# A change to a kernel

A Trainium2 kernel in Tile for eight cores. Each change is traced through the code before it is run; then its result is given, and at the end why.

## The inputs

From the reference program:

~~~python
kernel_name = 'mk_xattn_seq_d1_seqx_r4_00811d'
~~~

The reference program's inputs, by name, type and shape, before any split over the cores:

~~~text
x: bfloat16 [4, 512, 256]
ctx_1024: bfloat16 [4, 512, 256]
L0_xattn_ln_q_g: bfloat16 [256]
L0_xattn_ln_q_b: bfloat16 [256]
L0_xattn_ln_k_g: bfloat16 [256]
L0_xattn_ln_k_b: bfloat16 [256]
L0_xattn_ln_v_g: bfloat16 [256]
L0_xattn_ln_v_b: bfloat16 [256]
L0_xattn_w_q: bfloat16 [256, 256]
L0_xattn_w_k: bfloat16 [256, 256]
L0_xattn_w_v: bfloat16 [256, 256]
L0_xattn_w_fc: bfloat16 [256, 256]
L0_xattn_b_fc: bfloat16 [256]
~~~

## The kernel

This version passes the check below.

~~~python
from contextlib import ExitStack
from concourse import bass, mybir
from concourse.libnrt import (
    PhysicalAddress,
    get_dma_mask_from_physical,
    logical_to_physical_core_id,
)
from concourse.masks import make_identity
ACT = mybir.ActivationFunctionType
ALU = mybir.AluOpType
AX = mybir.AxisListType
BF = mybir.dt.bfloat16
F32 = mybir.dt.float32
ENG = mybir.EngineType
EPS = 1e-5
def input_shard_spec():
    return {
        "x": (("core_a", "core_b"), "hbm", None),
        "ctx_1024": (("core_a", "core_b"), None, None),
    }
def kernel(tc, ins, outs):
    nc = tc.nc
    out = outs[0]
    P = "L0_xattn_"
    xf = ins["x"][:].rearrange("b s d -> (b s) d").rearrange("(t p) d -> p t d", t=2)
    cf = ins["ctx_1024"][:].rearrange("b s d -> (b s) d").rearrange("(t p) d -> p t d", t=4)
    ov = out[:].rearrange("b s d -> (b s) d").rearrange("(r t p) d -> t p r d", r=8, t=2)
    with (
        tc.sbuf_pool(name="sb", bufs=1) as sb,
        tc.tile_pool(name="pp", bufs=16) as pp,
        tc.psum_pool(name="psA", bufs=2) as psA,
        tc.psum_pool(name="psM", bufs=2) as psM,
        tc.manual_schedule(engines={ENG.PE, ENG.Activation, ENG.DVE, ENG.Pool}),
    ):
        stack = ExitStack()
        gath = [sb.tile([128, 8, 256], BF, name=f"gath{t}") for t in range(2)]
        cc_cm = tc.collective(replica_groups=[list(range(8))], shared_outs=[g[:] for g in gath], sems=2)
        xx = sb.tile([128, 2, 256], BF, name="xx")
        cx = [sb.tile([128, 2, 256], BF, name=f"cx{t}") for t in range(2)]
        W = {n: sb.tile([128, 2, 256], BF, name=n) for n in ("w_q", "w_k", "w_v", "w_fc")}
        NG = 5
        gbq = sb.tile([4, 128], BF, name="gbq")
        gbk = sb.tile([2, 128], BF, name="gbk")
        gbv = sb.tile([4, 128], BF, name="gbv")
        bfc = sb.tile([128, 256], BF, name="bfc")
        def wload(n):
            nc.sync.dma_start(out=W[n][:], in_=ins[P + n][:].rearrange("(t p) d -> p t d", p=128))
        nc.sync.dma_start(out=xx[:], in_=xf)
        nc.sync.dma_start(out=cx[0][:], in_=cf[:, 0:2, :])
        wload("w_q")
        wload("w_k")
        nc.sync.dma_start(out=cx[1][:], in_=cf[:, 2:4, :])
        wload("w_v")
        wload("w_fc")
        nc.scalar.preload_act_table_set("natural_log_exp_and_others")
        warm = sb.tile([128, 512], BF, name="warm")
        nc.vector.memset(warm[:], 0.0)
        eps = sb.tile([128, 2], F32, name="eps")
        nc.vector.memset(eps[:, 0:1], EPS)
        nc.vector.memset(eps[:, 1:2], -0.5)
        WT = {}
        for n in ("w_q", "w_k"):
            WT[n] = sb.tile([128, 2, 4, 4, 32], BF, name=n + "T")
            nc.vector.memset(WT[n][:], 0.0)
        for n in ("w_v", "w_fc"):
            WT[n] = sb.tile([128, 2, 256], BF, name=n + "T")
        vaug = [sb.tile([128, 16, 17], BF, name=f"vaug{t}") for t in range(4)]
        for t in range(4):
            nc.vector.memset(vaug[t][:, :, 16:17], 1.0)
        ident = sb.tile([128, 128], BF, name="ident")
        GQ, BQ, GK, GV, BV = range(NG)
        gnames = ("ln_q_g", "ln_q_b", "ln_k_g", "ln_v_g", "ln_v_b")
        gdst = (gbq[0:2, :], gbq[2:4, :], gbk[:], gbv[0:2, :], gbv[2:4, :])
        def gload(i):
            nc.gpsimd.dma_start(out=gdst[i], in_=ins[P + gnames[i]][:].rearrange("(t p) -> t p", p=128))
        for i in range(3):
            gload(i)
        make_identity(nc, ident[:])
        gload(3)
        psH_cm = tc.psum_pool(name="psH", bufs=1)
        psH = psH_cm.__enter__()
        wps = psH.tile([128, 512], F32, tag="wps", name="wps")
        def keep_warm(n, wps):
            for z in range(n):
                nc.tensor.matmul(wps[:], warm[:, 0:128], warm[:], start=True, stop=True)
        keep_warm(6, wps)
        order = [("x", 0), ("c", 0), ("x", 1), ("c", 1), ("c", 2), ("c", 3)]
        idx = {k: i for i, k in enumerate(order)}
        src = {("x", t): xx[:, t, :] for t in range(2)} | {("c", t): cx[t // 2][:, t % 2, :] for t in range(4)}
        nrm = {k: sb.tile([128, 256], BF, name=f"nrm{k[0]}{k[1]}") for k in order}
        st = sb.tile([128, 6, 6], F32, name="st")
        mv = sb.tile([128, 6, 2], F32, name="mv")
        ve = sb.tile([128, 6], F32, name="ve")
        rstd = sb.tile([128, 6], F32, name="rstd")
        def bn(k):
            nc.vector.bn_stats(out=st[:, idx[k], :], in_=src[k])
        def aggr(k):
            nc.vector.bn_aggr(out=mv[:, idx[k], :], in_=st[:, idx[k], :])
        def rs_act(k):
            i = idx[k]
            nc.scalar.activation(ve[:, i : i + 1], mv[:, i, 1:2], ACT.Ln, bias=eps[:, 0:1])
            nc.scalar.activation(rstd[:, i : i + 1], ve[:, i : i + 1], ACT.Exp, scale=-0.5)
        def rs(k):
            i = idx[k]
            nc.gpsimd.tensor_tensor(out=ve[:, i : i + 1], in0=mv[:, i, 1:2], in1=eps[:, 0:1], op=ALU.add)
            nc.gpsimd.tensor_tensor(out=rstd[:, i : i + 1], in0=ve[:, i : i + 1], in1=eps[:, 1:2], op=ALU.pow)
        def norm(k):
            i = idx[k]
            nc.vector.tensor_scalar(
                out=nrm[k][:], in0=src[k], scalar1=mv[:, i, 0:1], scalar2=rstd[:, i : i + 1],
                op0=ALU.subtract, op1=ALU.mult,
            )
        def transp(dst, k):
            for hf in range(2):
                nc.tensor.transpose(dst[:, hf, :], nrm[k][:, hf * 128 : (hf + 1) * 128], ident[:])
        def wtransp(dst, n):
            for hf in range(2):
                for t in range(2):
                    nc.tensor.transpose(
                        dst[:, hf, t * 128 : (t + 1) * 128], W[n][:, t, hf * 128 : (hf + 1) * 128], ident[:]
                    )
        xqT = [sb.tile([128, 2, 128], BF, name=f"xqT{t}") for t in range(2)]
        cT = [sb.tile([128, 2, 128], BF, name=f"cT{t}") for t in range(4)]
        QT = [sb.tile([128, 4, 128], BF, name=f"QT{t}") for t in range(2)]
        KTall = sb.tile([128, 4, 4, 128], BF, name="KT")
        KT = [KTall[:, t] for t in range(4)]
        gsc = sb.tile([128, 2 * NG], F32, name="gsc")
        gsb = sb.tile([128, 2], BF, name="gsb")
        def g(i, hf):
            return gsc[:, 2 * i + hf : 2 * i + hf + 1]
        def proj(dst, wt, rhs):
            for gg in range(4):
                for hf in range(2):
                    nc.tensor.matmul(
                        dst[:, gg, :], wt[:, hf, gg].rearrange("p i c -> p (i c)"), rhs[:, hf, :],
                        start=(hf == 0), stop=(hf == 1),
                    )
        vps, cps, kps = {}, {}, {}
        def v_pe(t):
            vps[t] = psM.tile([128, 256], F32, tag="m", name="vp")
            for hf in range(2):
                nc.tensor.matmul(vps[t][:], cT[t][:, hf, :], WT["w_v"][:, hf, :], start=(hf == 0), stop=(hf == 1))
        def v_out(t):
            nc.vector.tensor_copy(vaug[t][:, :, 0:16], vps[t][:].rearrange("p (h d) -> p h d", h=16))
        def c_pe(t):
            cps[t] = psM.tile([128, 2, 128], BF, tag="m", name="cp")
            transp(cps[t], ("c", t))
        def c_out(t):
            nc.vector.tensor_copy(cT[t][:], cps[t][:])
        def k_pe(t):
            kps[t] = psM.tile([128, 4, 128], F32, tag="m", name="kp")
            proj(kps[t], WT["w_k"], cT[t])
        def k_out(t):
            nc.vector.tensor_copy(KT[t], kps[t][:])
        def xaff(eng, t, xp, hf):
            if eng is nc.scalar:
                eng.activation(xqT[t][:, hf, :], xp, ACT.Identity, bias=g(BQ, hf), scale=g(GQ, hf))
            else:
                eng.tensor_scalar(
                    out=xqT[t][:, hf, :], in0=xp, scalar1=g(GQ, hf), scalar2=g(BQ, hf),
                    op0=ALU.mult, op1=ALU.add,
                )
        pad = "p (g i c) -> p g i c"
        gps = psM.tile([128, 4], BF, tag="m", name="gps")
        nc.tensor.transpose(gps[:], gbq[:], ident[0:4, 0:4])
        wqp = psH.tile([128, 2, 256], BF, name="wqp")
        wkp = [psH.tile([128, 256], BF, name=f"wkp{hf}") for hf in range(2)]
        xp0 = [psA.tile([128, 128], BF, tag="av", name=f"xp{hf}") for hf in range(2)]
        def wk_pe(hf):
            for t in range(2):
                nc.tensor.transpose(
                    wkp[hf][:, t * 128 : (t + 1) * 128], W["w_k"][:, t, hf * 128 : (hf + 1) * 128], ident[:]
                )
        bn(("x", 0))
        aggr(("x", 0))
        rs_act(("x", 0))
        bn(("c", 0))
        aggr(("c", 0))
        rs_act(("c", 0))
        nc.vector.tensor_copy(gsc[:, 0:4], gps[:])
        wtransp(wqp, "w_q")
        wk_pe(0)
        norm(("x", 0))
        nc.scalar.copy(
            WT["w_q"][:, :, :, :, 1:17], wqp[:].rearrange("p t (g i c) -> p t g i c", g=4, i=4)
        )
        bn(("x", 1))
        for hf in range(2):
            nc.tensor.transpose(xp0[hf][:], nrm[("x", 0)][:, hf * 128 : (hf + 1) * 128], ident[:])
        norm(("c", 0))
        aggr(("x", 1))
        rs(("x", 1))
        gload(4)
        wk_pe(1)
        gpk = psM.tile([128, 2], BF, tag="m", name="gpk")
        nc.tensor.transpose(gpk[:], gbk[:], ident[0:2, 0:2])
        cp = psM.tile([128, 2, 128], BF, tag="m", name="cp")
        transp(cp, ("c", 0))
        xaff(nc.vector, 0, xp0[0][:], 0)
        xaff(nc.scalar, 0, xp0[1][:], 1)
        nc.vector.tensor_copy(gsc[:, 4:6], gpk[:])
        nc.vector.tensor_scalar(
            out=WT["w_k"][:, 0, :, :, 1:17], in0=wkp[0][:].rearrange(pad, g=4, i=4),
            scalar1=g(GK, 0), scalar2=None, op0=ALU.mult,
        )
        nc.scalar.activation(
            WT["w_k"][:, 1, :, :, 1:17], wkp[1][:].rearrange(pad, g=4, i=4), ACT.Copy, scale=g(GK, 1)
        )
        nc.vector.tensor_copy(cT[0][:], cp[:])
        qp = psA.tile([128, 4, 128], F32, tag="av", name="qp")
        proj(qp, WT["w_q"], xqT[0])
        nc.scalar.copy(QT[0][:], qp[:])
        bn(("c", 1))
        norm(("x", 1))
        aggr(("c", 1))
        rs(("c", 1))
        kpa = psA.tile([128, 2, 128], F32, tag="av", name="kpa")
        kpb = psH.tile([128, 2, 128], F32, tag="wps", name="kpb")
        for gg in range(4):
            for hf in range(2):
                nc.tensor.matmul(
                    (kpa, kpb)[gg // 2][:, gg % 2, :], WT["w_k"][:, hf, gg].rearrange("p i c -> p (i c)"),
                    cT[0][:, hf, :], start=(hf == 0), stop=(hf == 1),
                )
        nc.vector.tensor_copy(KT[0][:, 0:2], kpa[:])
        nc.scalar.copy(KT[0][:, 2:4], kpb[:])
        xp1 = [psM.tile([128, 128], BF, tag="m", name=f"xq{hf}") for hf in range(2)]
        for hf in range(2):
            nc.tensor.transpose(xp1[hf][:], nrm[("x", 1)][:, hf * 128 : (hf + 1) * 128], ident[:])
        psH_cm.__exit__(None, None, None)
        psS = stack.enter_context(tc.psum_pool(name="psS", bufs=2))
        chunks = []
        for kt in range(2):
            for q in range(2):
                for ip in range(2):
                    chunks.append((q, 0, 128, ip, [0, 1, 2, 3], [kt]))
        for gp in range(2):
            for ip in range(2):
                chunks.append((0, 0, 128, ip, [2 * gp, 2 * gp + 1], [2, 3]))
        for gp in range(2):
            for ip in range(2):
                chunks.append((1, 0, 128, ip, [2 * gp, 2 * gp + 1], [2, 3]))
        NC = len(chunks)
        sps, pts = {}, {}
        def fill_bank(n):
            if av[0] is None:
                av_bank(0)
            for z in range(n):
                nc.tensor.matmul(bank[0][:], warm[:, 0:128], warm[:], start=True, stop=True, skip_group_check=True)
        def score(n, sp=None):
            q, q0, qn, ip, gs, kts = chunks[n]
            if sp is None:
                sp = psS.tile([128, 2, 512], F32, tag="s", name="sp")
            j = 0
            for kt in kts:
                for gg in gs:
                    for b in range(2):
                        i = 2 * ip + b
                        rows = slice(32 * i, 32 * i + 32)
                        nc.tensor.matmul(
                            sp[:, b, j * qn : (j + 1) * qn], KT[kt][rows, gg, :], QT[q][rows, gg, q0 : q0 + qn],
                            start=True, stop=True, tile_position=(32 * i, 0),
                        )
                    j += 1
            return sp
        def expo(n, sp=None):
            q, q0, qn, ip, gs, kts = chunks[n]
            sp = sp or sps[n]
            w = len(gs) * len(kts) * qn
            pt = pp.tile([128, 2, 512], BF, tag="pt", name="pt")
            nc.scalar.activation(pt[:, :, 0:w], sp[:, :, 0:w], ACT.Exp, scale=0.25)
            pts[n] = pt
        av, spare, bank = [None, None], [None, None], [None, None]
        def av_bank(q):
            bank[q] = psA.tile([128, 512], F32, tag="av", name="av")
            av[q] = bank[q][:, 0:272].rearrange("p (h d) -> p h d", d=17)
            spare[q] = bank[q][:, 272:512]
        def fill(q, n=1):
            for z in range(n):
                nc.tensor.matmul(
                    spare[q][:, 32:240], warm[:, 0:128], warm[:, 32:240],
                    start=False, stop=True, skip_group_check=True,
                )
        late = [None]
        def late_bank():
            late[0] = psS.tile([128, 2, 512], F32, tag="s", name="late")[:, 0, 0:136].rearrange("p (h d) -> p h d", d=17)
        def attv(n, groups=range(4)):
            q, q0, qn, ip, gs, kts = chunks[n]
            first = n == 2 * q
            if av[q] is None:
                av_bank(q)
            j = 0
            for kt in kts:
                for gg in gs:
                    for b in range(2 if gg in groups else 0):
                        h = 4 * gg + 2 * ip + b
                        dst = late[0][:, h - 8, :] if q and gg >= 2 else av[q][:, h, :]
                        nc.tensor.matmul(
                            dst, pts[n][:, b, j * qn : (j + 1) * qn], vaug[kt][:, h, :],
                            start=first, stop=(kt == 3), skip_group_check=True,
                        )
                        first = False
                    j += 1
        vb = sb.tile([128, 2], F32, name="vb")
        res = sb.tile([128, 2, 256], F32, name="res")
        rec, cs, ct, fot = {}, {}, {}, {}
        pieces = [(0, 0, 128), (1, 0, 128)]
        for z in range(2):
            rec[z] = sb.tile([128, 16, 1], F32, name=f"rec{z}")
            cs[z] = sb.tile([128, 16, 16], BF, name=f"cs{z}")
            ct[z] = sb.tile([128, 2, 128], BF, name=f"ct{z}")
        def normalise(z, lo, hi, acc=None):
            hs = slice(lo, hi)
            acc = av[z][:, hs] if acc is None else acc
            nc.vector.reciprocal(rec[z][:, hs, :], acc[:, :, 16:17])
            nc.vector.tensor_tensor(
                out=cs[z][:, hs, :], in0=acc[:, :, 0:16], in1=rec[z][:, hs, :].to_broadcast([128, hi - lo, 16]),
                op=ALU.mult,
            )
        def fc_t(z, c):
            q, q0, qn = pieces[z]
            r = slice(q0, q0 + qn)
            ctp = psM.tile([128, 128], BF, tag="m", name="ctp")
            nc.tensor.transpose(
                ctp[:, 0:qn], cs[z][r].rearrange("p h d -> p (h d)")[:, c * 128 : (c + 1) * 128], ident[r, r]
            )
            nc.vector.tensor_scalar(
                out=ct[z][:, c, 0:qn], in0=ctp[:, 0:qn], scalar1=vb[:, c : c + 1], scalar2=None, op0=ALU.add
            )
        def fc_m(z, c):
            q, q0, qn = pieces[z]
            r = slice(q0, q0 + qn)
            if c == 0:
                fot[z] = psM.tile([128, 256], F32, tag="m", name="fo")
            nc.tensor.matmul(
                fot[z][r, :], ct[z][:, c, 0:qn], WT["w_fc"][:, c, :], start=(c == 0), stop=(c == 1),
                **({} if qn == 128 else {"tile_position": (0, q0)}),
            )
        def add(z):
            q, q0, qn = pieces[z]
            r = slice(q0, q0 + qn)
            nc.vector.tensor_tensor(out=gath[q][r, 0, :], in0=fot[z][r, :], in1=res[r, q, :], op=ALU.add)
        def send(z):
            q, q0, qn = pieces[z]
            r = slice(q0, q0 + qn)
            for arm in tc.SwitchCoreId([ENG.Pool, ENG.SP], n=512):
                rank = arm.logical % 8
                dst_l = arm.logical - rank
                src_p = int(arm) % 128
                dst_p = logical_to_physical_core_id(dst_l, arm.node_id_4, trn_type="TRN2")
                pa = PhysicalAddress.from_phys(dst_p, node_id=arm.node_id_4)
                if rank:
                    cc.remote_dma(
                        gath[q][r, rank, :], gath[q][r, 0, :], remote_sem=cc.sems[z],
                        pid=pa.pnc, routing_id=pa.rid,
                        dma_engine_mask=get_dma_mask_from_physical(src_p, dst_p),
                    )
                else:
                    cc.wait_entry_barrier(synchronizes=[])
                    n = 0
                    for rr in range(1, 8):
                        sp_ = logical_to_physical_core_id(dst_l + rr, arm.node_id_4, trn_type="TRN2")
                        n += bin(get_dma_mask_from_physical(sp_, dst_p)).count("1")
                    cc.wait_inc(cc.sems[z], n, acquire=[gath[q][r]])
                    nc.sync.dma_start(out=ov[q][r], in_=gath[q][r])
        LIMIT = 300.0
        blk = sb.tile([128, 4], BF, name="blk")
        ones = sb.tile([128, 1], BF, name="ones")
        sq = [sb.tile([128, 4, 128], BF, name=f"sq{j}") for j in range(6)]
        nmax = sb.tile([128, 1], F32, name="nmax")
        over = sb.tile([128, 1], BF, name="over")
        flag = sb.tile([1, 1], mybir.dt.int32, name="flag")
        def square(j, eng=None):
            t = (QT[0][:], QT[1][:], *KT)[j]
            (eng or nc.gpsimd).tensor_tensor(out=sq[j][:], in0=t, in1=t, op=ALU.mult)
        def sqmax(j, k):
            nc.vector.tensor_tensor(out=sq[j][:], in0=sq[j][:], in1=sq[k][:], op=ALU.max)
        def sqnorms():
            nps = psM.tile([128, 32], F32, tag="m", name="nps")
            for c, j in enumerate((0, 2)):
                for gg in range(4):
                    nc.tensor.matmul(
                        nps[:, 16 * c + 4 * gg : 16 * c + 4 * gg + 4], sq[j][:, gg, :], blk[:], start=True, stop=True
                    )
            nc.vector.tensor_reduce(out=nmax[:], in_=nps[:], axis=AX.X, op=ALU.max)
            nc.vector.tensor_scalar(out=over[:], in0=nmax[:], scalar1=LIMIT, scalar2=None, op0=ALU.is_gt)
        def raise_flag():
            bp = psM.tile([1, 1], F32, tag="m", name="bp")
            nc.tensor.matmul(bp[:], over[:], ones[:], start=True, stop=True)
            nc.vector.tensor_scalar(out=flag[:], in0=bp[:], scalar1=0.5, scalar2=None, op0=ALU.is_gt)
        def shift_rows_and_redo():
            e0 = sb.tile([128, 1], F32, name="e0")
            idv = ident[:].rearrange("p (i c) -> p i c", c=32)
            e1 = sb.tile([128, 2], F32, name="e1")
            for z, c in enumerate((0, 17)):
                nc.vector.tensor_reduce(out=e1[:, z : z + 1], in_=idv[:, :, c], axis=AX.X, op=ALU.add)
            nc.vector.tensor_tensor(out=e0[:], in0=e1[:, 0:1], in1=e1[:, 1:2], op=ALU.add)
            mx = sb.tile([128, 2, 4, 4], F32, name="mx")
            qg = [sb.tile([128, 128], BF, name=f"qg{q}") for q in range(2)]
            kg = sb.tile([128, 4, 128], BF, name="kg")
            def group(gd):
                for q in range(2):
                    nc.vector.tensor_copy(qg[q][:], QT[q][:, gd, :].rearrange("p o k -> p (o k)"))
                nc.vector.tensor_copy(kg[:], KTall[:, :, gd, :].rearrange("p t o k -> p t (o k)"))
            with tc.For_i(0, 4) as gi:
                gd = bass.ds(gi, 1)
                group(gd)
                for q in range(2):
                    for i in range(4):
                        rows = slice(32 * i, 32 * i + 32)
                        ps = psM.tile([128, 4, 128], F32, tag="m", name="smax")
                        nc.tensor.matmul(
                            ps[:], qg[q][rows, :], kg[rows],
                            start=True, stop=True, tile_position=(32 * i, 0),
                        )
                        nc.vector.tensor_reduce(out=mx[:, q, i, gd], in_=ps[:], axis=AX.XY, op=ALU.max)
            for q in range(2):
                hi = sb.tile([128, 4, 4], BF, name=f"hi{q}")
                mxp = sb.tile([128, 4, 4, 32], BF, name=f"mxp{q}")
                nc.vector.memset(mxp[:], 0.0)
                nc.vector.tensor_scalar(out=hi[:], in0=mx[:, q], scalar1=-1.0, scalar2=None, op0=ALU.mult)
                nc.vector.tensor_copy(mxp[:, :, :, 0], hi[:].rearrange("p i g -> p g i"))
                nc.vector.scalar_tensor_tensor(
                    out=mxp[:, :, :, 17], in0=mx[:, q].rearrange("p i g -> p g i"), scalar=-1.0,
                    in1=hi[:].rearrange("p i g -> p g i"), op0=ALU.mult, op1=ALU.subtract,
                )
                for gg in range(4):
                    ps = psM.tile([128, 128], BF, tag="m", name="smt")
                    nc.tensor.transpose(ps[:], mxp[:, gg].rearrange("p i c -> p (i c)"), ident[:])
                    nc.vector.tensor_tensor(out=QT[q][:, gg, :], in0=QT[q][:, gg, :], in1=ps[:], op=ALU.add)
            nc.vector.tensor_scalar(out=KTall[:], in0=KTall[:], scalar1=e0[:], scalar2=None, op0=ALU.add)
            for q in range(2):
                nc.tensor.matmul(
                    av[q].rearrange("p h d -> p (h d)"), warm[:, 0:128], warm[:, 0:272],
                    start=True, stop=True, skip_group_check=True,
                )
            with tc.For_i(0, 4) as gi:
                gd = bass.ds(gi, 1)
                group(gd)
                for ip in range(2):
                    for q in range(2):
                        sp = sps[NC - 1]
                        for kt in range(4):
                            for b in range(2):
                                i = 2 * ip + b
                                rows = slice(32 * i, 32 * i + 32)
                                nc.tensor.matmul(
                                    sp[:, b, kt * 128 : (kt + 1) * 128],
                                    kg[rows, kt, :], qg[q][rows, :],
                                    start=True, stop=True, tile_position=(32 * i, 0),
                                )
                        pt = pp.tile([128, 2, 512], BF, tag="pt", name="pt")
                        nc.scalar.activation(pt[:], sp[:], ACT.Exp, scale=0.25)
                        for kt in range(4):
                            for b in range(2):
                                i = 2 * ip + b
                                nc.tensor.matmul(
                                    av[q].rearrange("p (g i) d -> p g i d", i=4)[:, gd, i, :].rearrange("p o d -> p (o d)"),
                                    pt[:, b, kt * 128 : (kt + 1) * 128],
                                    vaug[kt][:].rearrange("p (g i) d -> p g i d", i=4)[:, gd, i, :].rearrange("p o d -> p (o d)"),
                                    start=False, stop=True, skip_group_check=True,
                                )
            for q in range(2):
                normalise(q, 0, 16)
            first_half()
        def first_half():
            fc_t(0, 0)
            fc_t(0, 1)
            fc_m(0, 0)
            fc_m(0, 1)
            add(0)
            fc_t(1, 0)
        def S(n):
            sps[n] = score(n)
        def w_pe(n, b):
            for hf in range(2):
                for t in range(2):
                    nc.tensor.matmul(
                        bank[b][:, hf * 256 + t * 128 : hf * 256 + t * 128 + 128],
                        W[n][:, t, hf * 128 : (hf + 1) * 128], ident[:],
                        start=(hf + t == 0), stop=True, skip_group_check=True,
                    )
        def wv_out(hf):
            nc.vector.tensor_scalar(
                out=WT["w_v"][:, hf, :], in0=bank[1][:, hf * 256 : hf * 256 + 256],
                scalar1=g(GV, hf), scalar2=None, op0=ALU.mult,
            )
        S(0)
        S(1)
        xaff(nc.vector, 1, xp1[0][:], 0)
        xaff(nc.scalar, 1, xp1[1][:], 1)
        expo(0)
        square(0)
        bn(("c", 2))
        norm(("c", 1))
        aggr(("c", 2))
        rs(("c", 2))
        bn(("c", 3))
        qp1 = psM.tile([128, 4, 128], F32, tag="m", name="qp1")
        proj(qp1, WT["w_q"], xqT[1])
        c_pe(1)
        fill_bank(1)
        av_bank(1)
        nc.tensor.matmul(bank[1][:, 0:4], gbv[:], ident[0:4, 0:4], start=True, stop=True, skip_group_check=True)
        nc.vector.tensor_copy(QT[1][:], qp1[:])
        expo(1)
        aggr(("c", 3))
        rs(("c", 3))
        c_out(1)
        nc.vector.tensor_copy(gsc[:, 6:10], bank[1][:, 0:4])
        nc.gpsimd.tensor_copy(gsb[:], gsc[:, 2 * BV : 2 * BV + 2])
        S(2)
        k_pe(1)
        S(3)
        expo(2)
        nc.vector.memset(ones[:], 1.0)
        nc.vector.tensor_reduce(
            out=blk[:], in_=ident[:].rearrange("p (i c) -> p i c", c=32), axis=AX.X, op=ALU.max
        )
        norm(("c", 2))
        square(1, nc.vector)
        c_pe(2)
        w_pe("w_v", 1)
        k_out(1)
        square(2)
        square(3)
        norm(("c", 3))
        c_out(2)
        S(4)
        expo(3)
        c_pe(3)
        wv_out(0)
        c_out(3)
        wv_out(1)
        S(5)
        k_pe(2)
        k_out(2)
        square(4)
        expo(4)
        S(6)
        k_pe(3)
        sqmax(0, 1)
        k_out(3)
        expo(5)
        v_pe(0)
        v_out(0)
        square(5, nc.vector)
        sqmax(2, 3)
        sqmax(4, 5)
        sqmax(2, 4)
        cc = cc_cm.__enter__()
        nc.gpsimd.dma_start(out=bfc[:], in_=ins[P + "b_fc"][:].unsqueeze(0).to_broadcast([128, 256]))
        for t in range(2):
            nc.gpsimd.tensor_tensor(out=res[:, t, :], in0=xx[:, t, :], in1=bfc[:], op=ALU.add)
        S(7)
        expo(6)
        S(8)
        v_pe(1)
        v_out(1)
        attv(0)
        expo(7)
        S(9)
        attv(1)
        attv(4)
        expo(8)
        S(10)
        wvr = sb.tile([128, 2, 256], BF, name="wvr")
        nc.vector.tensor_copy(wvr[:], bank[1][:].rearrange("p (h d) -> p h d", h=2))
        v_pe(2)
        v_out(2)
        attv(5)
        expo(9)
        S(11)
        v_pe(3)
        v_out(3)
        sqnorms()
        expo(10)
        S(12)
        attv(8)
        wfp = psM.tile([128, 2, 256], BF, tag="m", name="wfp")
        wtransp(wfp, "w_fc")
        nc.vector.tensor_copy(WT["w_fc"][:], wfp[:])
        expo(11)
        S(13)
        attv(9)
        attv(10)
        raise_flag()
        expo(12)
        S(14)
        attv(11)
        normalise(0, 0, 16)
        vbp = psM.tile([128, 2], F32, tag="m", name="vbp")
        for c in range(2):
            for hf in range(2):
                nc.tensor.matmul(
                    vbp[:, c : c + 1], wvr[:, hf, c * 128 : (c + 1) * 128], gsb[:, hf : hf + 1],
                    start=(hf == 0), stop=(hf == 1),
                )
        nc.vector.tensor_copy(vb[:], vbp[:])
        lo, hi = (0, 1), (2, 3)
        attv(2, lo)
        attv(3, lo)
        expo(13)
        unsafe = nc.values_load(
            flag[0:1, 0:1], engines=[ENG.PE, ENG.Activation, ENG.DVE, ENG.Pool, ENG.SP], min_val=0, max_val=1,
            skip_runtime_bounds_check_because="is_gt writes 0 or 1",
        )
        S(15)
        attv(6, lo)
        attv(7, lo)
        fc_t(0, 0)
        fc_t(0, 1)
        expo(14)
        attv(12)
        attv(13)
        normalise(1, 0, 8)
        late_bank()
        attv(2, hi)
        for n in (3, 6, 7):
            attv(n, hi)
        fc_m(0, 0)
        fc_m(0, 1)
        add(0)
        attv(14)
        fc_t(1, 0)
        expo(15)
        attv(15)
        normalise(1, 8, 16, late[0])
        with tc.If(unsafe != 0, preferred_fallthrough_block=False):
            shift_rows_and_redo()
        send(0)
        fc_t(1, 1)
        fc_m(1, 0)
        fc_m(1, 1)
        add(1)
        send(1)
        cc_cm.__exit__(None, None, None)
        stack.close()
~~~

## The check

Each version is built for the chip and then run in the instruction-level simulator with its race detector on. The run must end, and the outputs must be finite and agree with the reference within bounds. A version can fail by a data race, a semaphore race, a deadlock, NaN or inf, wrong values, a read of memory that it has not written, or a refusal by the build. The simulator fills memory that was never written with NaN and refuses most reads of bytes that still belong to an earlier tile. Tile gives a tile its slot at its first write; tiles of one tag take their slots in the order in which the code first writes them, while other ready work may be reordered; a deadlock over slots is found when the kernel is built. The race detector takes semaphore waits and drains, with what follows from them, as order. Queue order serves between TensorE's matmuls and transposes, except in the row-tile case below; on another engine it does not order a compute instruction's write after an earlier compute instruction's read, whatever the distance. It also counts as data races, when nothing orders them, two engines on one PSUM bank and 32-partition quadrant, reads included; two matmuls from different row tiles of one tiling mode into one bank and quadrant; and two Pool instructions in which different Q7 cores both read or both write the same 16 partitions, the cores being counted from each operand's start partition. A wait on an engine's compute instruction covers its earlier compute instructions. Most reads of SBUF or PSUM bytes last written under another tensor's name are refused, padding included.

## Change 1, to the kernel above

~~~diff
--- before.py
+++ after.py
@@ -247,6 +247,7 @@
                 av_bank(0)
             for z in range(n):
                 nc.tensor.matmul(bank[0][:], warm[:, 0:128], warm[:], start=True, stop=True, skip_group_check=True)
+        busy = (10, 11, 12, 13)
         def score(n, sp=None):
             q, q0, qn, ip, gs, kts = chunks[n]
             if sp is None:
@@ -260,6 +261,12 @@
                         nc.tensor.matmul(
                             sp[:, b, j * qn : (j + 1) * qn], KT[kt][rows, gg, :], QT[q][rows, gg, q0 : q0 + qn],
                             start=True, stop=True, tile_position=(32 * i, 0),
+                        )
+                    if n in busy and j < 2:
+                        idle = slice(64 * (1 - ip), 64 * (1 - ip) + 64)
+                        nc.tensor.matmul(
+                            spare[0][:, 0:240], warm[idle, 0:128], warm[idle, 0:240],
+                            start=False, stop=True, tile_position=(64 * (1 - ip), 0), skip_group_check=True,
                         )
                     j += 1
             return sp
@@ -545,9 +552,6 @@
         v_pe(0)
         v_out(0)
         square(5, nc.vector)
-        sqmax(2, 3)
-        sqmax(4, 5)
-        sqmax(2, 4)
         cc = cc_cm.__enter__()
         nc.gpsimd.dma_start(out=bfc[:], in_=ins[P + "b_fc"][:].unsqueeze(0).to_broadcast([128, 256]))
         for t in range(2):
@@ -557,29 +561,34 @@
         S(8)
         v_pe(1)
         v_out(1)
+        wvr = sb.tile([128, 2, 256], BF, name="wvr")
+        nc.vector.tensor_copy(wvr[:], bank[1][:].rearrange("p (h d) -> p h d", h=2))
         attv(0)
         expo(7)
         S(9)
         attv(1)
         attv(4)
+        v_pe(2)
         expo(8)
         S(10)
-        wvr = sb.tile([128, 2, 256], BF, name="wvr")
-        nc.vector.tensor_copy(wvr[:], bank[1][:].rearrange("p (h d) -> p h d", h=2))
-        v_pe(2)
+        sqmax(2, 3)
+        sqmax(4, 5)
+        sqmax(2, 4)
         v_out(2)
         attv(5)
+        v_pe(3)
+        v_out(3)
         expo(9)
         S(11)
-        v_pe(3)
-        v_out(3)
+        wfp = psM.tile([128, 2, 256], BF, tag="m", name="wfp")
+        wtransp(wfp, "w_fc")
+        nc.vector.tensor_copy(WT["w_fc"][:], wfp[:])
         sqnorms()
         expo(10)
         S(12)
         attv(8)
-        wfp = psM.tile([128, 2, 256], BF, tag="m", name="wfp")
-        wtransp(wfp, "w_fc")
-        nc.vector.tensor_copy(WT["w_fc"][:], wfp[:])
+        lo, hi = (0, 1), (2, 3)
+        attv(2, lo)
         expo(11)
         S(13)
         attv(9)
@@ -597,8 +606,6 @@
                     start=(hf == 0), stop=(hf == 1),
                 )
         nc.vector.tensor_copy(vb[:], vbp[:])
-        lo, hi = (0, 1), (2, 3)
-        attv(2, lo)
         attv(3, lo)
         expo(13)
         unsafe = nc.values_load(
~~~

### Trace

1. Hunks in order.
 - `busy = (10, 11, 12, 13)`: a Python constant.
 - `score`: two extra matmuls per busy chunk, reading `warm[idle, ...]` and writing `spare[0][:, 0:240]` of `bank[0]` with `start=False`.
 - The three `sqmax` calls move after S(10) on DVE.
 - `wvr` copy of `bank[1]` moves before attv(0). `v_pe(2)` moves before expo(8), `v_pe(3)`/`v_out(3)` before S(11), and `wfp` (tag "m") after S(11).
 - `lo, hi` and `attv(2, lo)` (`bank[1]`) move after attv(8).

2. Operands of the new matmul. Chunks 8 to 11 are q=0 with ip 0,1,0,1; chunks 12 to 15 are q=1 with the same ips. So n=10 and 12 use `warm[64:128]` at (64, 0), and n=11 and 13 use `warm[0:64]` at (0, 0). Start partitions match the row positions. `spare[0]` is `bank[0][:, 272:512]`, so 240 columns end at 512 × 4 = 2048 bytes, exactly one bank. `warm` is memset over all 128 partitions and 512 columns. Each operand is legal and written.

3. Do the zeros damage attention sums? `fill_bank(1)` created `bank[0]` before S(10). attv(0) has `first` true and clears the bank's bits once, before any busy chunk. A filler with `start=False` clears none; it writes or adds zeros in columns 272 to 511, while av[0] holds 0 to 271. The sums stay intact.

4. Can score and filler collide? Score n writes `sp[:, b]`, one bank per b, in a psS tile; the filler writes a psA bank. For n=10, score rows lie in 0 to 63 and filler rows in 64 to 127. The banks are distinct.

5. Can two fillers collide? S(10) writes `bank[0]` from row tile 64, S(11) from row tile 0: one 64-row mode, same bytes, all quadrants. The Trainium skill's PSUM page says different row tiles may not access one bank at once and leaves synchronisation to software. S(11) waits on expo(9), which follows S(9), so no semaphore covers S(10)'s fillers. What lies between on PE: `attv(5)` and `v_pe(3)`, with K=128 over every row. Between S(11) and S(12): `wtransp` and `sqnorms`, also full-height. Between S(12) and S(13): attv(8) and `attv(2, lo)`. Each pair is therefore separated by matmuls sharing rows with both tiles. The TensorE page states that matmuls start and end in program order, and a full-height matmul is not a sibling row tile of either filler. Queue order through it serves, provided the detector chains it; this remains the delicate point.

6. Filler against attv in `bank[0]`: 64-row mode against full height, not two row tiles of one mode; the bytes are disjoint as well. The only DVE reader of `bank[0]` is `normalise(0, 0, 16)`, after attv(11). S(13)'s fillers precede attv(9) to attv(11), and a wait on attv(11) covers them. S(14) and S(15) have none, so nothing new writes under that read.

7. Is `wvr` early enough and complete? `w_pe("w_v", 1)` filled all 512 columns long before; both `wv_out` calls also precede. The next writer of `bank[1]` is `attv(2, lo)`, and the copy now stands further ahead of it. The first chunk there remains n=2 with `start=True`, then attv(3, lo). `pts[2]` and `vaug[0]` exist. `attv(2, hi)` still opens the late bank by itself.

8. Tag "m", two slots: vp0, vp1, vp2, vp3, wfp, nps, bp, vbp. v_pe(2) needs v_out(0), and v_pe(3) needs v_out(1). wfp needs v_out(2), which follows the sqmax calls on DVE. nps needs v_out(3), bp needs the w_fc copy, vbp needs the `over` chain. DVE order is wvr, sqmax ×3, v_out(2), v_out(3), w_fc copy, reductions. None awaits a later PE instruction, so no cycle forms.

9. `sqmax` inputs: squares 2, 3 and 4 are Pool work issued before `cc_cm.__enter__()`, and square 5 is on DVE. No Pool instruction reads what a moved call writes. `sqnorms` reads sq[0] and sq[2] after the last sqmax in code. attv(8) needs vaug[2] and vaug[3], both copied before S(12). `hi` is defined before use.

10. Weighing: values, slots and first writes all hold. The riskiest access is the filler's alternating row tile in `bank[0]`; full-height matmuls such as `attv(5)` between successive busy scores close it. A pass is forecast, with a PSUM row-tile race as the leading alternative.

Verdict before the run: it passes the check (chance of passing: 69 in 100).

### Result

The version failed with a data race.

~~~text
concourse.bass_interp.WorkerRaceCondition: Worker process crashed during simulation: 1 (exit code 1), 2 (exit code 1), 3 (exit code 1), 4 (exit code 1), 5 (exit code 1), 6 (exit code 1), 7 (exit code 1), 8 (exit code 1)
Worker 1 raised bass_rust.PsumBankConflict: PSUM bank conflict (core 0): PE WRITE(av_328) and the earlier PE WRITE(av_328) both use PSUM bank 0, partitions 0-31, and nothing orders them: the earlier instruction is PE instruction #396 and engine PE is only synchronized with PE instructions through #348. PSUM collision: two Tensor Engine matmuls from different row tiles (stationary operands at SBUF partitions 64 and 0, tiling mode 64x128) write the same PSUM bank quadrant (partitions 0-127 and 0-127) without ordering. The PE array runs different row tiles of one tiling mode concurrently; on trn2 [cut]
Prior Instruction I-530 :  PE Matmult out=[dt.float32@av_328_set+272:[[512, 128], [1, 240]]] in=[dt.bfloat16@warm_129_set+32768:[[512, 64], [1, 240]], dt.bfloat16@warm_129_set+32768:[[512, 64], [1, 128]]] start_tensor_calc=False stop_tensor_calc=True tile_size=(64, 128) tile_position=(64, 0) ldweights=False  layer=timed_kernel
Current Instruction I-556 :  PE Matmult out=[dt.float32@av_328_set+272:[[512, 128], [1, 240]]] in=[dt.bfloat16@warm_129_set:[[512, 64], [1, 240]], dt.bfloat16@warm_129_set:[[512, 64], [1, 128]]] start_tensor_calc=False stop_tensor_calc=True tile_size=(64, 128) tile_position=(0, 0) ldweights=False  layer=timed_kernel
Prior Instruction Traceback:
File "kernel.py", line 573, in kernel
S(10)
File "kernel.py", line 481, in S
sps[n] = score(n)
File "kernel.py", line 267, in score
nc.tensor.matmul(
~~~

## Trying a fix

The message names two fillers in `av_328`, PSUM bank 0: I-530 from S(10), stationary operand at partition 64, and I-556 at partition 0, both in mode 64x128. The second is likely S(11)'s, since ip is 0 for n=10 and 1 for n=11, and `idle` flips with it. PE instruction #396 is the earlier one, while PE is synchronized with PE only through #348. Full-height matmuls such as `attv(5)` lie between, but they supply queue order, not a wait. The line at fault is the fixed `spare[0]`. The same slip recurs from S(11) to S(12) and from S(12) to S(13). One cure is to give each row tile its own bank. `spare[1]` serves as the second: `wvr` has already copied `bank[1]`, and attention there uses columns 0 to 271. Indexing by `ip` keeps every filler on idle rows.

~~~diff
--- before.py
+++ after.py
@@ -266,5 +266,5 @@
                         idle = slice(64 * (1 - ip), 64 * (1 - ip) + 64)
                         nc.tensor.matmul(
-                            spare[0][:, 0:240], warm[idle, 0:128], warm[idle, 0:240],
+                            spare[ip][:, 0:240], warm[idle, 0:128], warm[idle, 0:240],
                             start=False, stop=True, tile_position=(64 * (1 - ip), 0), skip_group_check=True,
                         )
~~~

Chunks 10 and 12 now write only `bank[0]` from row 64, and chunks 11 and 13 only `bank[1]` from row 0. S(11)'s filler must wait for the earlier `wvr` read; that DVE copy waits for no later PE work. Its zeros precede `attv(2, lo)`, whose start clears bits once; S(13)'s clear none. Both `normalise` reads follow the last fillers. No slot is added. A fault hidden by the early stop remains the main risk. Chance of passing: 88 in 100.

The patched version passed the check.

The pass confirms that separate banks by row tile close the race, and no other fault showed; that I-556 is S(11)'s was inferred, and the patched version was not run on a chip. This cures the fault: same-tile fillers may share a bank in queue order. It keeps every filler. It gives up S(11)'s freedom from the `wvr` copy, whose bank its fillers now write. A bank for each row tile is not the only cure: a wait or drain that covers the earlier filler before the later one is issued would order the pair too.

## Why change 1 failed

The rule stands on the Trainium skill's PSUM page and in the stated check: different row tiles of one tiling mode may not write one bank and quadrant unordered, and queue order does not serve. Before the change no fillers ran inside `score`, and `attv` writes `bank[0]` only at full height.

The skill page measures true overlaps of this kind as error 1004 or wrong sums on a chip. Whether these two, with full-height matmuls between them, ever overlap there was not run.

The trace in hindsight. Step 5 went wrong. It found the very pair, and that no semaphore covers S(10)'s fillers, then closed it with "Queue order through it serves, provided the detector chains it". The proviso was assumed. The check as stated says queue order serves between TensorE's matmuls and transposes, "except in the row-tile case below", and lists waits, drains and what follows from them as order; an intervening full-height matmul is neither. The cited sentence about program-order completion could not override that, since the PSUM page records an error for different row tiles all the same.

Step 5's finding that no semaphore covers S(10)'s fillers was right: the message shows PE synchronized only through #348, before the filler at #396. Step 10 kept this race as the leading alternative yet ranked it below a pass.

The patched version keeps step 4's disjoint score and filler banks, step 6's filler beside attv, and the moved code of steps 7 to 9, and its run reported no fault in them. Step 6 did overlook one reader: `normalise(q, 0, 16)` in `shift_rows_and_redo` also reads `bank[0]` on DVE, but it comes after every filler, so the conclusion stands. Step 7's "further ahead" is not borne out: four `S` calls stand between the `wvr` copy and `attv(2, lo)` both before and after the change, which leaves its conclusion untouched.

To carry over. When matmuls from different row tiles of one tiling mode write one PSUM bank and quadrant, look for a wait or drain covering the earlier one before the later is issued, or give each row tile its own bank; full-height matmuls in between do not count as order for the checker.
